# A change to a kernel

A Trainium2 kernel in raw Bass. Each change is traced through the code before it is run; then its result is given, and at the end why.

## The inputs

From the reference program:

~~~python
kernel_name = 'mk_gnn_preln_d1_gnn_r8_d11a39'
_drawn_inputs = setup_inputs
def setup_inputs(seed: int=0):
    np.random.seed(seed)
    _w = jnp.asarray
    def _rec_inputs():
        import jax
        import jax.numpy as jnp
        _gk = jax.random.key(seed)
        x = -0.0005121 + 1.001 * jax.random.normal(jax.random.fold_in(_gk, 1), (6250, 64), jnp.float32)
        src = jax.random.randint(jax.random.fold_in(_gk, 2), (200000,), 0, 6250, jnp.int32)
        dst = jax.random.randint(jax.random.fold_in(_gk, 3), (200000,), 0, 6250, jnp.int32)
        _o = jnp.argsort(dst, stable=True)
        src = src[_o]
        dst = dst[_o]
        edge_type_16 = jax.random.randint(jax.random.fold_in(_gk, 12), (200000,), 0, 16, jnp.int32)
        return (x, src, dst, edge_type_16)
    x, src, dst, edge_type_16 = _rec_inputs()
    def _L0_gnn_setup():
        import jax, jax.numpy as jnp
        import numpy as np
        N_NODES = 6250
        N_EDGES = 100000
        D_IN = 64
        D_OUT = 64
        NUM_RELS = 16
        key = jax.random.key(seed)
        k1, k2, k3, k4, k5 = jax.random.split(key, 5)
        feat = jax.random.normal(k1, (N_NODES, D_IN), dtype=jnp.float32)
        weight = jax.random.normal(k2, (NUM_RELS, D_IN, D_OUT), dtype=jnp.float32) * 0.05
        src = jax.random.randint(k3, (N_EDGES,), 0, N_NODES, dtype=jnp.int32)
        dst = jax.random.randint(k4, (N_EDGES,), 0, N_NODES, dtype=jnp.int32)
        etypes = jax.random.randint(k5, (N_EDGES,), 0, NUM_RELS, dtype=jnp.int32)
        return {'feat': feat, 'weight': weight, 'src': src, 'dst': dst, 'etypes': etypes}
    _L0_gnn_all = _L0_gnn_setup()
    _L0_gnn_in = {k: v for k, v in _L0_gnn_all.items() if k in ('weight',)}
    del _L0_gnn_all
    return {'x': x, 'src': src, 'dst': dst, 'edge_type_16': edge_type_16, 'L0_gnn_weight': _L0_gnn_in['weight']}
def setup_inputs(seed=0):
    import zlib
    import numpy as np
    out = dict(_drawn_inputs(seed))
    spreads = {}
    factors = {}
    for name, (base, spread) in spreads.items():
        noise = np.random.default_rng([zlib.crc32(name.encode()), seed]).standard_normal(out[name].shape)
        drawn = base * np.exp(spread * noise) if base else spread * noise
        out[name] = jnp.asarray(drawn.astype(out[name].dtype))
    for name, factor in factors.items():
        out[name] = (out[name] * factor).astype(out[name].dtype)
    return out
~~~

## The kernel

This version passes the check below. Parts that the changes do not touch are left out, as marked.

~~~python
import itertools
from contextlib import ExitStack
import numpy as np
import concourse.bass as bass
import concourse.mybir as mybir
F32 = mybir.dt.float32
F16 = mybir.dt.float16
BF16 = mybir.dt.bfloat16
I32 = mybir.dt.int32
ALU = mybir.AluOpType
ACT = mybir.ActivationFunctionType
AX = mybir.AxisListType.X
P = 128
EPS = 1e-5
BANK = 512
# ... lines 16 to 19 left out
def gnn_program(nc, x, src, dst, etype, weight, out):
    N, D = x.shape
    E = src.shape[0]
    R = weight.shape[0]
    NT = -(-N // P)
    NLAST = N - (NT - 1) * P
# ... lines 26 to 32 stand in the diff
    NPR, PT = NS // 2, 2 * SJ
    NSA = P
    NSB = NS - NSA
    NGR = NS // GR
    KR, HCH, GB, MB = 22, ((0, 9), (9, SQ)), -(-SQ // 2), 9
    HPART, HRING = max(high - low for low, high in HCH), 3
    SEDGE = SJ * P
    KEYS = R * SW
    S_END = NS * SEDGE
    PJ, PW, PRING, PHOTS = 6, 32, 8, 6
    PEDGE = PJ * P
    NP = -(-(E - S_END) // PEDGE)
    PREST = E - S_END - (NP - 1) * PEDGE
    PFIRST = (PEDGE - PREST) // P
    PSKIP = PEDGE - PREST - PFIRST * P
    tiles_of = lambda m: range(PFIRST if m == NP - 1 else 0, PJ)
    rows_of = lambda m, j: slice(PSKIP if m == NP - 1 and j == PFIRST else 0, P)
    BCR = 2
    PAIRS = -(-NT // 2)
    TRING = 3
    NFULL = N // NT
    NODD = N - NFULL * NT
# ... lines 55 to 86 stand in the diff
        return (k - 1) // 5 + 1 if k < T_PIECES and (k - 1) % 5 == 0 and (k - 1) // 5 + 1 < PAIRS else None
    def product(k):
# ... lines 89 to 94 stand in the diff
    GST = 8
    GS = ET // GST
    GTAIL = ET - GS * GST
    EBFULL = E // (P * P)
    RESTQ = E // P - EBFULL * P
    gbanks = tuple((b, min(b + 4, EB)) for b in range(0, EB, 4))
    PALL = sum(len(tiles_of(m)) for m in range(NP))
    before = lambda m: m * PJ
    marks, starts, now = [], [], 0.0
    for i, (n, c) in enumerate(STREAM):
        if c == 0:
            starts.append(now)
        now += 0.1
# ... lines 108 to 130 stand in the diff
    due = 0.0
    for i in range(FETCHES):
        at = FIRST + (LAST - FIRST) * i / FETCHES
        four = i - len(tile_time)
        spills = four < NGR and starts[2 * four + 1] <= at or len(tile_time) == PALL
        at = max(at, starts[2 * four + 1]) if spills else at
        mark = min((mark for mark in marks if mark[0] >= due), default=marks[-1], key=lambda mark: abs(mark[0] - at))
        due = mark[0] + LEAST
        fetches.append((mark, four if spills else None))
        if not spills:
            tile_time.append(max(at, mark[0]))
    place = [min(n for n in range(NPR) if starts[n] >= tile_time[before(m) + len(tiles_of(m)) - 1] + 1.4 + LANDED or n == NPR - 1)
             for m in range(NP)]
    sums_in = [[m for m in range(NP) if place[m] == n] for n in range(NPR)]
    batch = [place[m] // 2 for m in range(NP)]
    batches = [[m for m in range(NP) if batch[m] == k] for k in range(NPR // 2 + 1)]
    adds_of = lambda k: GR * (k >= 1) + len(batches[k])
    added_by = lambda k: sum(adds_of(i) for i in range(k + 1))
    def target_bank(k):
        return ps[(7, 5)[k % 2]]
    def sum_place(m):
        at = GR * SW + batches[batch[m]].index(m) * PW
        return slice(at, at + PW)
    assert GR == 4 and GR * SW + max(len(ms) for ms in batches) * PW <= BANK and max(len(ms) for ms in sums_in) <= len(sum_at)
# ... lines 155 to 161 stand in the diff
    rel_dram = nc.dram_tensor("rel_dram", [NPR * SQ, P], F16).ap()
    ctx = ExitStack()
    sb = lambda name, shape, dt=F32: ctx.enter_context(nc.sbuf_tensor(name, shape, dt))
    sem = lambda name: ctx.enter_context(nc.semaphore(name))
    with ctx:
# ... lines 167 to 174 left out
        hT = sb("hT", [P, 2, P])
        row_idx = sb("row_idx", [P, PJ, NP], I32)
        key_p = sb("key_p", [P, PJ, NP])
        vals = sb("vals", [P, NS, SJ, 4], F16)
# ... lines 179 to 182 left out
        spill_rank = sb("spill_rank", [P, NPR, PT])
        spill_hot = sb("spill_hot", [P, SJ, 2 * XC], F16)
# ... lines 185 to 190 left out
        win_x = sb("win_x", [P, 2, GR * SW])
        iota_own = sb("iota_own", [P, GR * SW])
# ... lines 193 to 195 left out
        iota_key = sb("iota_key", [P, R * SW], F16)
# ... lines 197 to 199 left out
        node_id = sb("node_id", [P, SK])
# ... lines 201 to 204 left out
        base_row = sb("base_row", [1, NS + NP], I32)
# ... lines 206 to 214 left out
        HOTC = HRING * SK * HPART * P // 2
# ... lines 216 to 220 left out
        at = 0
# ... lines 222 to 232 left out
        U2 = BCR * SQ * P // 2 + MB * ROW + GR * KEYS + PT * CAP // 2
# ... lines 234 to 239 left out
        agg = u2[:, a0:a0 + GR * KEYS].rearrange("p (s c) -> p s c", s=GR)
        a0 += GR * KEYS
        slot_hot = u2[:, a0:a0 + PT * CAP // 2].bitcast(F16).rearrange("p (j z) -> p j z", j=SJ)
        u3 = sb("u3", [P, TRING * 2 * RD])
        t_out = u3[:, :].rearrange("p (k t c) -> p k t c", k=TRING, t=2)
# ... lines 245 to 251 left out
        ps = [ctx.enter_context(nc.psum_tensor(f"ps{i}", [P, BANK], F32)) for i in range(8)]
# ... lines 253 to 264 left out
        s_tpc, s_tev = sem("s_tpc"), sem("s_tev")
        s_tw = [sem(f"s_tw{k}") for k in range(TRING)]
        s_ranges, s_ranked, s_slots, s_vals, s_z, s_zev, s_relT, s_relrow = (
            sem(f"s_{n}") for n in ("ranges", "ranked", "slots", "vals", "z", "zev", "relT", "relrow"))
# ... lines 269 to 280 left out
        s_out = [sem("s_out_sp"), sem("s_out_act")]
        s_gpad, s_gld, s_gprep, s_gT, s_gE = (sem(f"s_{n}") for n in ("gpad", "gld", "gprep", "gT", "gE"))
        s_gix, s_goh, s_gmm, s_gadd = (sem(f"s_{n}") for n in ("gix", "goh", "gmm", "gadd"))
        s_gg = [sem(f"s_gg{k}") for k in range(GST)]
# ... lines 285 to 300 stand in the diff
            with eng.If(over > 0):
                general(eng)
            if otherwise:
                with eng.Else():
                    otherwise(eng)
        OB = 8
        out_groups = [(a, min(a + OB, NT)) for a in range(0, NT, OB)]
        def store_out(eng, which):
            n = 0
            for g, (a, b) in enumerate(out_groups):
# ... lines 311 to 313 left out
                there = out[0:NFULL * NT, :].rearrange("(p t) d -> p t d", t=NT)
                for low, high in ((0, EVEN), (EVEN, NFULL)):
                    eng.dma_start(there[low:high, a:b, :], res[low:high, a:b, :]).then_inc(s_out[which], 16)
                    n += 16
                there = min(b, NODD)
                if there > a:
                    eng.dma_start(out[NFULL * NT + a:NFULL * NT + there, :].rearrange("(o t) d -> o t d", o=1),
                                  res[NFULL:P, a:there, :]).then_inc(s_out[which], 16)
# ... lines 322 to 325 left out
        def _(sp):
            def load_x(c):
                a, b = CH[c]
                there = x[0:NFULL * NT, :].rearrange("(p t) d -> p t d", t=NT)
                for low, high in ((0, EVEN), (EVEN, NFULL)):
                    sp.dma_start(x_sb[low:high, a:b, :], there[low:high, a:b, :]).then_inc(s_x[c], 16)
                if a < NODD:
                    there = min(b, NODD)
                    sp.dma_start(x_sb[NFULL:P, a:there, :],
                                 x[NFULL * NT + a:NFULL * NT + there, :].rearrange("(o t) d -> o t d", o=1)).then_inc(s_x[c], 16)
# ... lines 336 to 358 left out
            sp.dma_start(base_row[:, NS:].rearrange("o (s u) -> o s u", u=1), base_p[0:NP, :]).then_inc(s_row_p, 16)
            for g in range(2, NPR):
# ... lines 361 to 363 left out
                if g == ROW_AT:
                    sp.wait_ge(s_tev, T_PIECES)
# ... lines 366 to 370 left out
                if g == KEY_TURN_AT:
                    sp.wait_ge(s_base_b, 1)
                    sp.dma_start(base_row[:, NSA:NS].rearrange("o (s u) -> o s u", u=1), base_b[0:NSB, :]).then_inc(s_row_b, 16)
            def general(sp):
                sp.wait_ge(s_gpad, 3)
                for arr, name in ((src, "src"), (etype, "typ"), (dst, "dst")):
                    there = g_nat[name].bitcast(I32).rearrange("q (b p) -> q b p", p=P)
# ... lines 378 to 386 left out
        def _(pool):
# ... lines 388 to 422 left out
            pool.wait_ge(s_tev, PIECES)
# ... lines 424 to 439 left out
            for m in range(NP):
# ... lines 441 to 443 left out
                for j in tiles_of(m):
                    while fetches[0][1] is not None:
# ... lines 446 to 472 left out
        def _(act):
# ... lines 474 to 476 left out
            for arr, name, s in ((src, "src_p", s_src_p), (etype, "typ_p", s_typ_p), (dst, "dst_p", s_dst_p)):
                there = arr[S_END:S_END + (NP - 1) * PEDGE].rearrange("(s f) -> s f", s=NP - 1)
                for low, high in ((0, PEVEN), (PEVEN, NP - 1)):
                    act.dma_start(nat[name][low:high, :].bitcast(I32), there[low:high, :]).then_inc(s, 16)
                act.dma_start(nat[name][NP - 1:NP, :].bitcast(I32), arr[E - PEDGE:E].rearrange("(s f) -> s f", s=1)).then_inc(s, 16)
# ... lines 482 to 488 left out
            def take_turned(n):
                which, a, b = n // 2, n % 2 * 4, (4, SJ)[n % 2]
                act.wait_ge(s_turn_s, n + 1)
                seen = ps[6 + n % 2][:, 0:(b - a) * NSA].rearrange("p (j s) -> p s j", s=NSA)
                to = vals[:, 0:NSA, a:b, (0, 1, 3)[which]]
                act.copy(to, seen).then_inc(s_turned_s, 1)
            def take_piece(k):
                act.wait_ge(s_tpc, k + 1)
# ... lines 497 to 513 stand in the diff
                        act.dma_start(rows, t_out[:, i % TRING, 0:n, :]).then_inc(s_tw[i % TRING], 16)
            def take_z(g):
                act.wait_ge(s_z, g + 1)
                if g >= 3:
                    act.wait_ge(s_khot, (g - 2) * SQ)
                    act.wait_ge(s_relT, g - 2)
                for a in range(2):
                    rows = slice(a * CAP, (a + 1) * CAP)
                    act.copy(z_sb[rows, g % 3, :, :].rearrange("p v q -> p (v q)"),
                             ps[6][rows, a * 2 * SQ:(a + 1) * 2 * SQ]).then_inc(s_zev, 1)
            def take_rel(g):
                act.wait_ge(s_relT, g + 1)
                if g >= 2:
                    act.wait_ge(s_rel[g % 2], 16 * (g // 2))
                act.copy(rel_row[:, g % 2, :], ps[6][0:SQ, 0:P]).then_inc(s_relrow, 1)
            def take_spilled(g):
                act.wait_ge(s_xz, g + 1)
                w = g // 2
                if w >= 2:
                    act.wait_ge(s_xwin, w - 1)
                act.copy(spill_z[:, w % 2, :], ps[6][:, 480:488]).then_inc(s_xzev, 1)
            def take_last(part):
                act.wait_ge(s_turn_b, part + 1)
                for i, v in (((0, 0), (1, 1)), ((0, 3),))[part]:
                    seen = ps[6][:, 128 + i * SJ * NSB:128 + (i + 1) * SJ * NSB].rearrange("p (j s) -> p s j", s=NSB)
# ... lines 539 to 547 stand in the diff
                if i == 1:
                    take_turned(4)
                    take_turned(5)
                if i == 4:
                    take_std(1)
                    take_std(2)
                if i == 5:
# ... lines 555 to 560 stand in the diff
                    act.wait_ge(s_gat, u + 1)
                    if u >= MB:
                        last_n, last_b = divmod(u - MB, GB)
                        act.wait_ge(s_agg, last_n * SQ + min(2 * last_b + 2, SQ))
                    width = min(2, SQ - 2 * b)
                    act.copy(msg_s[:, u % MB, 0:width, :].rearrange("p q c -> p (q c)"),
                             ps[gather_bank(u)][:, 0:width * ROW]).then_inc(s_gev, 1)
            def take_sums(n):
                act.wait_ge(s_agg, (n + 1) * SQ)
                g = n // 2
                if g >= 1:
                    act.wait_ge(s_fl, g)
                for a in range(2):
# ... lines 574 to 581 stand in the diff
                    take_spilled(spilled(n, c))
                if c == 2 and n in (TURN_AT, KEY_TURN_AT):
# ... lines 584 to 595 stand in the diff
                    act.wait_ge(s_gT, n + 1)
                    act.copy(g_row[:, a * P:b * P], ps[n % 4][:, 0:(b - a) * P])
                    act.copy(g_key[:, a * P:b * P], ps[4 + n % 4][:, 0:(b - a) * P]).then_inc(s_gE, 1)
            general_if_over(act, general)
            store_out(act, 1)
        @block.vector
        def _(dve):
# ... lines 603 to 644 left out
            step(dve.tensor_scalar(qid_s, rel_s, (SK - 1) / 2, 1.0 / SK, ALU.subtract, ALU.mult))
# ... lines 646 to 648 left out
            step(dve.scalar_tensor_tensor(rel_s, qid_s, float(-SK), rel_s, ALU.mult, ALU.add))
# ... lines 650 to 658 left out
            dve.scalar_tensor_tensor(dst_s, typ_s.bitcast(I32), float(SW), dst_s, ALU.mult, ALU.add).then_inc(s_nat_k, 1)
            def gathered_indices():
                src_p, typ_p, dst_p = (nat[n][0:NP, :] for n in ("src_p", "typ_p", "dst_p"))
                dve.wait_ge(s_dst_p, 48)
                dve.tensor_reduce(min_p[0:NP, :], dst_p.bitcast(I32), AX, ALU.min)
                step(dve.tensor_reduce(max_p[0:NP, :], dst_p.bitcast(I32), AX, ALU.max))
                dve.tensor_scalar(base_p[0:NP, :], min_p[0:NP, :], 0.0, float(N), ALU.max, ALU.min).then_inc(s_base_p, 1)
                dve.scalar_tensor_tensor(excess[0:NP, 1:2], max_p[0:NP, :], float(1 - PW), min_p[0:NP, :], ALU.add, ALU.subtract)
                dve.wait_ge(s_src_p, 48)
                dve.wait_ge(s_typ_p, 48)
                step(dve.scalar_tensor_tensor(typ_p, src_p.bitcast(I32), float(P * R), typ_p.bitcast(I32), ALU.mult, ALU.add))
                step(dve.tensor_scalar(src_p, src_p.bitcast(I32), float(NT // 2), 1.0 / NT, ALU.subtract, ALU.mult))
                step(dve.tensor_scalar(src_p, src_p, ROUND, ROUND, ALU.add, ALU.subtract))
                dve.scalar_tensor_tensor(typ_p, src_p, float(R - NT * P * R), typ_p, ALU.mult, ALU.add)
                step(dve.tensor_scalar(dst_p, dst_p.bitcast(I32), min_p[0:NP, :], None, ALU.subtract))
                dve.nop(nofuse=True).then_inc(s_nat_p, 1)
            def sort_ranges(g):
                if g == 0:
                    dve.wait_ge(s_const, 8)
                    dve.wait_ge(s_turned_s, 2)
                else:
                    dve.wait_ge(s_vals, g)
                    dve.wait_ge(s_ranked, g)
                qids = vals[:, 2 * g:2 * g + 2, :, 0:1].rearrange("p s j v -> p (s j) v").to_broadcast([P, PT, SQ])
                dve.tensor_tensor(ranges[:, :, :], qids, repeat(iota_range[:, :], PT), ALU.is_equal).then_inc(s_ranges, 1)
            def placed(hots, first, ranks, n):
                there = hots[:, :, :].rearrange("p j (a z) -> p a j z", a=2)
# ... lines 686 to 688 left out
            def sort_slots(g):
                dve.wait_ge(s_ranked, g + 1)
                dve.wait_ge(s_ranges, g + 1)
                step(dve.tensor_tensor(ranks[:, :, :], ps[6][:, 0:PT * SQ].rearrange("p (c q) -> p c q", q=SQ), ranges[:, :, :],
                                       ALU.mult))
                step(dve.tensor_reduce(rank[:, :], ranks[:, :, :], AX, ALU.add))
                if g >= 1:
                    dve.wait_ge(s_z, g)
                    dve.wait_ge(s_srank, g)
                placed(slot_hot, 0, rank[:, :], CAP).then_inc(s_slots, 1)
                dve.tensor_scalar(spill_mask[:, :], rank[:, :], float(CAP), None, ALU.is_ge).then_inc(s_mask, 1)
# ... lines 700 to 719 left out
            def sort_values(g):
                if g == 0:
                    dve.wait_ge(s_turned_s, 6)
                else:
                    dve.wait_ge(s_z, g)
                each = ranges[:, :, :].rearrange("p c (o q) -> p c o q", o=1).to_broadcast([P, PT, 2, SQ])
                mine = vals[:, 2 * g:2 * g + 2, :, 1::2].rearrange("p s j (v o) -> p (s j) v o", o=1)
                dve.tensor_tensor(spreadv[:, :, :, :], each, mine.to_broadcast([P, PT, 2, SQ]), ALU.mult).then_inc(s_vals, 1)
# ... lines 728 to 731 left out
            def last_supers(n):
# ... lines 733 to 749 left out
                if n == KEY_AT:
                    step(dve.tensor_scalar(late_c, late_c.bitcast(I32), min_b[0:NSB, :], 1.0, ALU.subtract, ALU.add))
                    dve.wait_ge(s_typ_b, 16)
                    dve.scalar_tensor_tensor(late_c, late_b.bitcast(I32), float(SW), late_c, ALU.mult, ALU.add).then_inc(s_nat_b, 1)
# ... lines 754 to 787 left out
            def source_hots(n, c):
                b, part, (low, high) = n % BCR, len(HCH) * n + c, HCH[c]
                dve.wait_ge(s_bc[b], 16 * (n // BCR + 1))
                if part >= HRING:
                    last_n, last_c = divmod(part - HRING, len(HCH))
                    dve.wait_ge(s_gat, GB * last_n + -(-HCH[last_c][1] // 2))
                for k in range(SK):
                    there = min(high, (NT - k + SK - 1) // SK)
                    last = dve.tensor_scalar(hot[:, part % HRING, k, 0:(there - low) * P], bc[:, b, low * P:there * P],
                                             node_id[:, k:k + 1], None, ALU.is_equal)
                last.then_inc(s_hot, 1)
            def key_hots(n, low, high):
                dve.wait_ge(s_zev, 2 * (n + 1))
                for q in range(low, high):
                    v = n * SQ + q
                    if v >= KR:
                        dve.wait_ge(s_agg, v - KR + 1)
                    dve.tensor_scalar(khot[:, v % KR, :], iota_key[:, :], z_sb[:, n % 3, 1, q:q + 1], None, ALU.is_equal).then_inc(s_khot, 1)
            def gathered_hots(m):
                if m == 0:
                    dve.wait_ge(s_tev, PIECES)
                    for k in range(TRING):
# ... lines 810 to 814 left out
            def add_sums(k):
                bank = target_bank(k)
                def add(rows, base, width, at):
# ... lines 818 to 820 left out
                    dve.tensor_tensor(here, here, bank[rows, at], ALU.add).then_inc(s_add, 1)
# ... lines 822 to 825 left out
                if (k - 1) * GR == NSA:
                    dve.wait_ge(s_row_b, 16)
                _, bases = nc.values_load_multi_w_load_instructions(
                    base_row[0:1, (k - 1) * GR:k * GR], engines=[dve.engine], min_val=0, max_val=N,
# ... lines 830 to 833 left out
                for i, base in enumerate(bases):
                    add(slice(0, P), base, SW, slice(i * SW, (i + 1) * SW))
                if batches[k]:
                    if batches[k][0] == 0:
                        dve.wait_ge(s_row_p, 16)
                    _, bases = nc.values_load_multi_w_load_instructions(
                        base_row[0:1, NS + batches[k][0]:NS + batches[k][-1] + 1], engines=[dve.engine], min_val=0, max_val=N,
                        skip_runtime_bounds_check_because="the bases are clamped to it where they are made")
# ... lines 842 to 862 stand in the diff
                    if n + 3 < NPR:
                        sort_ranges(n + 3)
                if ahead:
                    source_hots(n + 1, 0)
                if n % 2 == 0 and n >= 4:
# ... lines 868 to 874 stand in the diff
                for m in sums_in[n + 1] if ahead else ():
                    gathered_hots(m)
                if ahead:
                    key_hots(n + 1, KEYS_AT[1], KEYS_AT[2])
                if n % 2 == 1 and n + 2 < NPR:
                    spilled_rows((n + 1) // 2)
                if ahead:
                    key_hots(n + 1, KEYS_AT[2], KEYS_AT[3])
                last_supers(n)
                if n == NPR - 3:
# ... lines 885 to 887 left out
                if n == NPR - 2:
                    dve.wait_ge(s_excessT, 1)
                    step(dve.tensor_reduce(flag[:, :], ps[6][0:1, 0:P], AX, ALU.max))
                    dve.tensor_scalar(flag_int[:, :], flag[:, :], 0.0, None, ALU.max).then_inc(s_flag, 1)
            def last_sums(dve):
                before_last = added[0]
                add_sums(NPR // 2 - 1)
                add_sums(NPR // 2)
                all_added, added[0] = added[0], before_last
                return all_added
            def general(dve):
# ... lines 899 to 909 left out
                with dve.Fori(0, GS + 1) as s:
                    dve.tensor_copy(g_idx[:, :], g_row[:, bass.ts(s, GST)]).then_inc(s_gix, 1)
                    for w in range(NT):
# ... lines 913 to 918 left out
                        dve.tensor_tensor(here, here, ps[0][0:D, 0:P], ALU.add).then_inc(s_gadd, 1)
# ... lines 920 to 922 left out
            for g, (a, b) in enumerate(out_groups):
                dve.wait_ge(s_oT, g + 1)
                for half in range(2):
                    for i in range(a, b, OB // 2):
                        n = min(b - i, OB // 2)
                        bank = ps[g % 4 * 2 + (i - a) // (OB // 2)][:, 0:n * P].rearrange("p (t h d) -> p t h d", h=2, d=D)
                        other = (x_sb, res)[half][:, i:i + n, :]
                        if half:
                            dve.wait_ge(s_half, 2 * g + 1 + (i > a))
                        last = dve.tensor_tensor(res[:, i:i + n, :], bank[:, :, half, :], other, ALU.add)
                        if half == 0:
                            last.then_inc(s_half, 1)
                last.then_inc(s_res, 1)
        @block.tensor
        def _(pe):
# ... lines 938 to 945 stand in the diff
                    if r == 0:
                        pe.wait_ge(s_nat_p, 1)
                    name, a, b = ("typ_p", "dst_p")[r // 2], r % 2 * (PJ // 2), (PJ // 2, PJ)[r % 2]
                    for t in range(a, b):
                        last = pe.transpose(bank[:, (t - a) * NP:(t - a + 1) * NP], nat[name][0:NP, t * P:(t + 1) * P],
                                            ident[0:NP, 0:NP])
# ... lines 952 to 965 stand in the diff
                                     start=True, stop=True)
                last.then_inc(s_tpc, 1)
            def turn_s(n):
                name, a, b = ("qid_s", "rel_s", "dst_s")[n // 2], n % 2 * 4, (4, SJ)[n % 2]
                if n >= 2:
                    pe.wait_ge(s_turned_s, n - 1)
                for j in range(a, b):
                    last = pe.transpose(ps[6 + n % 2][:, (j - a) * NSA:(j - a + 1) * NSA],
                                        nat[name][0:NSA, j * P:(j + 1) * P], ident[0:NSA, 0:NSA])
                last.then_inc(s_turn_s, 1)
            def turn_excess():
                pe.wait_ge(s_excess, 1)
                pe.wait_ge(s_relrow, NPR)
                pe.wait_ge(s_xzev, NGR)
                pe.transpose(ps[6][0:1, 0:P], excess_max[:, :], ident[:, :]).then_inc(s_excessT, 1)
            def turn_last(part):
                pe.wait_ge(s_nat_b, part + 1)
                for i, of in enumerate(((late_c, late_a), (late_c,))[part]):
                    for j in range(SJ):
                        at = 128 + (i * SJ + j) * NSB
                        last = pe.transpose(ps[6][:, at:at + NSB], of[:, j * P:(j + 1) * P], ident[0:NSB, 0:NSB])
                last.then_inc(s_turn_b, 1)
            def sort_ranks(g):
                if g == TURN_AT + 3:
                    pe.wait_ge(s_turned_b, 2)
                if g == KEY_TURN_AT + 3:
                    pe.wait_ge(s_turned_b, 3)
                if g == 0:
                    pe.wait_ge(s_turned_s, 6)
                    pe.wait_ge(s_const, 8)
                pe.wait_ge(s_ranges, g + 1)
                if g >= 1:
                    pe.wait_ge(s_relrow, g)
                if g >= 2:
                    pe.wait_ge(s_xzev, g // 2)
                pe.matmul(ps[6][:, 0:PT * SQ], tri[:, :], ranges[:, :, :].rearrange("p c q -> p (c q)"), start=True, stop=False)
                to = ps[6][:, 0:PT * SQ].rearrange("p (s j q) -> p s j q", s=2, j=SJ)
                of = ranges[:, :, :].rearrange("p (s j) q -> p s j q", j=SJ)
                for j in range(SJ - 1):
                    n = SJ - 1 - j
                    earlier = of[:, :, j:j + 1, :].to_broadcast([P, 2, n, SQ])
                    last = pe.matmul(to[:, :, j + 1:, :], ones[:, :], earlier, start=False, stop=j == SJ - 2)
                last.then_inc(s_ranked, 1)
            def sort_permute(g):
                pe.wait_ge(s_slots, g + 1)
                pe.wait_ge(s_vals, g + 1)
                values = spreadv[:, :, :, :].rearrange("p (a j) v q -> p a j (v q)", j=SJ)
                for j in range(SJ):
                    last = pe.matmul(ps[6][:, 0:4 * SQ].rearrange("p (a c) -> p a c", a=2), slot_hot[:, j, :], values[:, :, j, :],
                                     start=j == 0, stop=j == SJ - 1)
                last.then_inc(s_z, 1)
            def rank_spilled(g):
                pe.wait_ge(s_zev, 2 * (g + 1))
                pe.wait_ge(s_mask, g + 1)
                pe.matmul(ps[6][:, 448:448 + PT], tri[:, :], spill_mask[:, :], start=True, stop=False)
                to = ps[6][:, 448:448 + PT].rearrange("p (s j) -> p s j", j=SJ)
                of = spill_mask[:, :].rearrange("p (s j) -> p s j", j=SJ)
                for j in range(SJ - 1):
                    n = SJ - 1 - j
                    last = pe.matmul(to[:, :, j + 1:], ones[:, :], of[:, :, j:j + 1].to_broadcast([P, 2, n]), start=False,
                                     stop=j == SJ - 2)
                last.then_inc(s_srank, 1)
            def permute_spilled(g):
                pe.wait_ge(s_shot, g + 1)
                pe.wait_ge(s_relrow, g + 1)
                if g >= 2:
                    pe.wait_ge(s_xzev, g // 2)
                at = g % 2 * 2 * XC
                for j in range(SJ):
                    last = pe.matmul(ps[6][at:at + 2 * XC, 480:488].rearrange("p (a v) -> p a v", a=2), spill_hot[:, j, :],
                                     vals[:, 2 * g:2 * g + 2, j, :], start=j == 0, stop=j == SJ - 1)
                last.then_inc(s_xz, 1)
            def sort_turn(g):
# ... lines 1039 to 1047 stand in the diff
                        turn_s(n)
                if i == 1:
                    pe.wait_ge(s_nat_k, 1)
                    turn_s(4)
                    turn_s(5)
                if i == 3:
                    sort_ranks(0)
                if i == 5:
                    sort_permute(0)
                if i == 6:
                    rank_spilled(0)
                    sort_turn(0)
                if i == 11:
# ... lines 1061 to 1068 stand in the diff
                    part = len(HCH) * n + (q >= HCH[1][0])
                    at = q - HCH[part % 2][0]
                    if at == 0:
                        pe.wait_ge(s_hot, part + 1)
                    if q % 2 == 0 and gather_before(u) >= 0:
                        pe.wait_ge(s_gev, gather_before(u) + 1)
                    there = ps[gather_bank(u)][:, q % 2 * ROW:(q % 2 + 1) * ROW]
                    blocks = range(q * SK, min(q * SK + SK, NT))
# ... lines 1077 to 1080 left out
                    for t in blocks:
                        last = pe.matmul(there, hot[:, part % HRING, t - q * SK, at * P:(at + 1) * P], parts[:, t, :],
# ... lines 1083 to 1085 left out
            def sum_sorted(n, c):
                if n >= 1 and c == 0:
                    pe.wait_ge(s_aev, 2 * n)
                def sums(q, part, half, keys=slice(0, KEYS)):
                    u, v = n * GB + q // 2, n * SQ + q
                    for a in range(2):
                        rows = slice(a * CAP, (a + 1) * CAP)
                        last = pe.matmul(ps[3 + a][half * D:(half + 1) * D, keys], msg_s[rows, u % MB, q % 2, part * D:(part + 1) * D],
                                         khot[rows, v % KR, keys], start=q == 0 and part < 2, stop=(q, part) == (SQ - 1, 2))
                    return last
                for b in banks_of(n, c):
                    both = range(2 * b, min(2 * b + 2, SQ))
                    pe.wait_ge(s_gev, n * GB + b + 1)
# ... lines 1099 to 1108 left out
            def weigh(g):
                k = g + 1
                pe.wait_ge(s_aev, (g + 1) * GR)
# ... lines 1112 to 1115 left out
                for r in range(R):
                    half, first = r % 2, r < 2
                    last = pe.matmul(target_bank(k)[half * D:(half + 1) * D, 0:GR * SW], w_cat[:, r, :], agg[:, :, r * SW:(r + 1) * SW],
                                     start=first, stop=r >= R - 2)
                    if r == R // 2 - 1:
                        last.then_inc(s_mid_fl, 1)
                        pe.matmul(target_bank(k)[0:D, 0:GR * SW], msg_x[:, g % 2, :], win_x[:, g % 2, :], start=False, stop=False)
                last.then_inc(s_fl, 1)
            def sum_gathered(m):
# ... lines 1125 to 1127 left out
                    pe.wait_ge(s_add, added_by(batch[m] - 2))
                tiles = tiles_of(m)
                for j in tiles:
                    rows, half = rows_of(m, j), j % 2
# ... lines 1132 to 1142 stand in the diff
                if spilled(n, c):
# ... lines 1144 to 1165 stand in the diff
            sum_sorted(*STREAM[-1])
            weigh(NGR - 1)
            def general(pe):
                pe.wait_ge(s_gprep, 1)
                for n, (a, b) in enumerate(gbanks):
                    for name, bank in (("row", ps[n % 4]), ("dstf", ps[4 + n % 4])):
                        for k in range(a, b):
                            last = pe.transpose(bank[:, (k - a) * P:(k - a + 1) * P], g_nat[name][:, k * P:(k + 1) * P], ident[:, :])
                    last.then_inc(s_gT, 1)
                pe.wait_ge(s_gE, len(gbanks))
                def supertile(s, tiles):
# ... lines 1177 to 1179 left out
                    with pe.Fori(0, NT) as w:
                        pe.wait_ge(s_goh, s * NT + w + 1)
                        for k in range(tiles):
                            rows = EREM if tiles < GST and k == tiles - 1 else P
                            last = pe.matmul(ps[0][0:D, 0:P], g_msg[0:rows, k, :], g_hot[0:rows, k, :],
# ... lines 1185 to 1191 left out
            for g, (a, b) in enumerate(out_groups):
                if g >= 4:
                    pe.wait_ge(s_res, g - 3)
                for t in range(a, b):
                    bank, i = ps[g % 4 * 2 + (t - a) // (OB // 2)], (t - a) % (OB // 2)
                    last = pe.transpose(bank[:, i * P:(i + 1) * P], accT[:, t:t + (P - 1) * NT + 1:NT], ident[:, :])
# ... lines 1198 to 1210 left out
~~~

## The check

Each version is built for the chip and then run in the instruction-level simulator with its race detector on. The run must end, and the outputs must be finite and agree with the reference within bounds. A version can fail by a data race, a semaphore race, a deadlock, NaN or inf, wrong values, a read of memory that it has not written, or a refusal by the build. The simulator fills memory that was never written with NaN and refuses most reads of bytes that still belong to an earlier tile.

## Change 1, to the kernel above

~~~diff
--- before.py
+++ after.py
@@ -26,7 +26,7 @@
     ROW = 3 * D
     RD = R * D
     assert 2 * D == P and RD == 2 * BANK
-    NS, SJ, SQ, SK, SW, GR = 140, 7, 17, 3, 32, 4
+    NS, SJ, SQ, SK, SW, GR = 136, 7, 17, 3, 32, 4
     CAP = P // 2
     XC = P // GR
     assert XC == SW
@@ -55,32 +55,23 @@
     EVEN, PEVEN = NFULL // 16 * 16, (NP - 1) // 16 * 16
     assert NS % GR == 0 and SQ * SK >= NT and NP <= P and NSA < NS and 3 * SEDGE <= NT * D and NFULL == P - 1 and PSKIP in (0, 32, 64, 96)
     ROUND = 1.5 * 2.0 ** 23
-    EARLY, SLOTS = 16, 50
     T_PIECES = 1 + 5 * (PAIRS - 1) + 2 * (NT - 2 * (PAIRS - 1))
     PIECES = T_PIECES + 4
-    E_PIECES = 1 + 5 * EARLY
-    T_PAIRS = -(-(PIECES - E_PIECES) // SLOTS)
-    CHUNKS = [((0, 2), (2, 4), (4, 6), (6, 8), (8, GB)) if n < T_PAIRS else ((0, 3), (3, 6), (6, GB)) for n in range(NPR)]
-    STREAM = [(n, c) for n in range(NPR) for c in range(len(CHUNKS[n]))]
-    weigh_at = [1 if n >= T_PAIRS else 4 for n in range(NPR)]
+    CHUNKS = ((0, 3), (3, 6), (6, GB))
+    STREAM = [(n, c) for n in range(NPR) for c in range(len(CHUNKS))]
+    weigh_at = 1
     sum_at = (0, 0, 1, 2)
-    def sort_pair(n, c, ahead, first, rest):
-        if n == 0:
-            return first.get(c)
-        return n + ahead if n + ahead < NPR and c == rest else None
-    permuted = lambda n, c: sort_pair(n, c, 2, {0: 1, 2: 2}, 0)
-    turned = lambda n, c: sort_pair(n, c, 2, {1: 1, 3: 2}, 1)
-    spilled = lambda n, c: sort_pair(n, c, 2, {4: 2}, 2)
-    ranked = lambda n, c: sort_pair(n, c, 3, {4: 3}, 2)
-    spilled_late = lambda n, c: 1 if (n, c) == (0, 1) else None
-    ranked_early = lambda n, c: 2 if (n, c) == (0, 2) else None
+    def sort_pair(n, c, ahead, at):
+        return n + ahead if n + ahead < NPR and c == at else None
+    permuted = lambda n, c: sort_pair(n, c, 2, 0)
+    turned = lambda n, c: sort_pair(n, c, 2, 1)
+    spilled = lambda n, c: sort_pair(n, c, 2, 2)
+    ranked = lambda n, c: sort_pair(n, c, 3, 2)
     def banks_of(n, c):
-        return range(*CHUNKS[n][c])
+        return range(*CHUNKS[c])
     def ranges_of(n, c):
-        a, b = CHUNKS[n][c]
+        a, b = CHUNKS[c]
         return range(2 * a, min(2 * b, SQ))
-    def pieces(n, c, some):
-        return [k for k in (E_PIECES + SLOTS * n + 10 * c + r for r in some) if n < T_PAIRS and k < PIECES]
     def turns(k):
         if k == 0:
             return 0
@@ -89,6 +80,10 @@
         i = (k - 1) // 5
         return i, k - 1 - 5 * i - (i + 1 < PAIRS)
     turned_by = lambda i: 0 if i == 0 else 1 + 5 * (i - 1)
+    def piece_bank(k):
+        return k - T_PIECES if k >= T_PIECES else 4 + turns(k) % 2 if turns(k) is not None else product(k)[1]
+    def piece_before(k):
+        return max((j for j in range(k) if piece_bank(j) == piece_bank(k)), default=-1)
     ET = -(-E // P)
     EREM = E - (ET - 1) * P
     EB = -(-ET // P)
@@ -108,23 +103,22 @@
         for b in banks_of(n, c):
             now += 0.082 * SK * min(2, SQ - 2 * b)
             marks.append((now, "gat", n * GB + b + 1))
-        now += 0.5 * len(pieces(n, c, range(10)))
         if i:
             now += 0.14
             last_n, last_c = STREAM[i - 1]
             for b in banks_of(last_n, last_c):
                 now += 0.214 * (3 if 2 * b + 1 < SQ else 1.5)
                 marks.append((now, "agg", last_n * SQ + min(2 * b + 2, SQ)))
-        now += 0.72 * (c == 0 and n > T_PAIRS)
+        now += 0.72 * (c == 0 and n > 0)
         for us, job, which in ((0.22, permuted, "z"), (0.4, turned, "relT"), (0.31, spilled, "xz"), (0.45, ranked, "ranked")):
             if job(n, c) is not None:
                 now += us
                 marks.append((now, which, job(n, c) + 1))
-        if n >= 2 and n % 2 == 0 and c == weigh_at[n]:
+        if n >= 2 and n % 2 == 0 and c == weigh_at:
             marks += [(now + 0.95, "mid", n // 2), (now + 1.9, "fl", n // 2)]
             now += 1.9
     starts.append(now)
-    FIRST, LAST, LANDED, LEAST = starts[T_PAIRS] - 6.0, now - 24.0, 5.0, 1.0
+    FIRST, LAST, LANDED, LEAST = 0.0, now - 24.0, 5.0, 1.0
     marks.sort()
     FETCHES = PALL + NGR
     fetches, tile_time = [], []
@@ -155,7 +149,7 @@
     assert 128 + 2 * SJ * NSB <= 448
     ROW_AT, RANGE_AT, SOURCE_AT, TURN_AT, KEY_LOAD_AT, WINDOW_AT, KEY_AT, KEY_TURN_AT, RELATION_AT = 6, 7, 8, 12, 16, 20, 21, 26, 30
     def gather_bank(u):
-        return u % 2 if u < T_PAIRS * GB else (u - T_PAIRS * GB) % 3
+        return u % 3
     def gather_before(u):
         return max((v for v in range(max(0, u - 3), u) if gather_bank(v) == gather_bank(u)), default=-1)
     table = nc.dram_tensor("table", [NT * P * R, D], F32).ap()
@@ -285,16 +279,6 @@
         t_writes = lambda k: len(range(k, PAIRS, TRING))
         blocks_of = lambda i: min(2, NT - 2 * i)
         fetched = lambda m: sum(len(tiles_of(k)) for k in range(m % PRING, m + 1, PRING))
-        def piece_slot(k):
-            if k >= T_PIECES:
-                return (2, 7, 5)[(k - T_PIECES) % 3]
-            return 2 if turns(k) is not None else (7, 5)[product(k)[1] % 2]
-        def piece_bank(k):
-            if k >= E_PIECES:
-                return ps[piece_slot(k)]
-            return ps[4 + turns(k) % 2] if turns(k) is not None else ps[product(k)[1]]
-        def piece_before(k):
-            return max((j for j in range(E_PIECES, k) if piece_slot(j) == piece_slot(k)), default=-1)
         def general_if_over(eng, general, otherwise=None):
             eng.wait_ge(s_flag, 1)
             over = eng.value_load(flag_int[0:1, 0:1], min_val=0, max_val=E)
@@ -497,17 +481,17 @@
                 if k >= T_PIECES:
                     r = k - T_PIECES
                     there, a, b = (row_idx, key_p)[r // 2], r % 2 * (PJ // 2), (PJ // 2, PJ)[r % 2]
-                    act.copy(there[:, a:b, :], piece_bank(k)[:, 0:(b - a) * NP].rearrange("p (j s) -> p j s", s=NP)).then_inc(s_tev, 1)
+                    act.copy(there[:, a:b, :], ps[piece_bank(k)][:, 0:(b - a) * NP].rearrange("p (j s) -> p j s", s=NP)).then_inc(s_tev, 1)
                 elif turns(k) is not None:
                     i = turns(k)
-                    act.copy(hT[0:D * blocks_of(i), i % 2, :], piece_bank(k)[0:D * blocks_of(i), 0:P]).then_inc(s_tev, 1)
+                    act.copy(hT[0:D * blocks_of(i), i % 2, :], ps[piece_bank(k)][0:D * blocks_of(i), 0:P]).then_inc(s_tev, 1)
                 else:
                     i, j = product(k)
                     n = blocks_of(i)
                     if j == 0 and i >= TRING:
                         act.wait_ge(s_tw[i % TRING], 16 * (i // TRING))
                     half, t = j // n, j % n
-                    act.copy(t_out[:, i % TRING, t, half * BANK:(half + 1) * BANK], piece_bank(k)[:, :]).then_inc(s_tev, 1)
+                    act.copy(t_out[:, i % TRING, t, half * BANK:(half + 1) * BANK], ps[piece_bank(k)][:, :]).then_inc(s_tev, 1)
                     if j == 2 * n - 1:
                         act.wait_ge(s_tev, k + 1)
                         rows = table[:, :].rearrange("(t p r) d -> p t (r d)", t=NT, r=R)[:, 2 * i:2 * i + n, :]
@@ -539,9 +523,9 @@
                     act.copy(vals[:, NSA:, :, v], seen).then_inc(s_turned_b, 1)
             take_std(0)
             take_piece(0)
-            for i in range(EARLY):
-                for j in range(5):
-                    take_piece(1 + 5 * i + j)
+            for i in range(PAIRS + 1):
+                for k in range(1 + 5 * i, min(6 + 5 * i, PIECES)):
+                    take_piece(k)
                 if i == 0:
                     for n in range(4):
                         take_turned(n)
@@ -555,6 +539,12 @@
                     take_z(0)
                 if i == 6:
                     take_rel(0)
+                if i == 18:
+                    take_z(1)
+                if i == 19:
+                    take_rel(1)
+                if i == 22:
+                    take_spilled(1)
             def take_messages(n, c):
                 for b in banks_of(n, c):
                     u = n * GB + b
@@ -574,8 +564,6 @@
                     act.copy(agg[:, n % 2 * 2 + a, :], ps[3 + a][:, :]).then_inc(s_aev, 1)
             for n, c in STREAM:
                 take_messages(n, c)
-                for k in pieces(n, c, range(6)):
-                    take_piece(k)
                 if turned(n, c):
                     take_rel(turned(n, c))
                 if spilled(n, c) and spilled(n, c) % 2 == 1:
@@ -584,12 +572,8 @@
                     take_last((TURN_AT, KEY_TURN_AT).index(n))
                 if c == 0 and n >= 1:
                     take_sums(n - 1)
-                for k in pieces(n, c, range(6, 10)):
-                    take_piece(k)
                 if permuted(n, c):
                     take_z(permuted(n, c))
-                if spilled_late(n, c):
-                    take_spilled(spilled_late(n, c))
             take_sums(NPR - 1)
             def general(act):
                 for n, (a, b) in enumerate(gbanks):
@@ -842,21 +826,18 @@
                     for m, base in zip(batches[k], bases):
                         add(slice(0 if len(tiles_of(m)) > 1 else tiles_of(m)[0] % 2 * D, P), base, PW, sum_place(m))
             dve.wait_ge(s_turn_s, 6)
-            source_hots(0, 0)
-            key_hots(0, 0, 6)
-            source_hots(0, 1)
             sort_slots(1)
             sort_values(1)
             sort_ranges(2)
-            key_hots(0, 6, SQ)
+            source_hots(0, 0)
+            key_hots(0, 0, 8)
+            source_hots(0, 1)
             sort_spilled(1)
+            gathered_indices()
+            key_hots(0, 8, SQ)
             spilled_rows(0)
-            sort_slots(2)
-            sort_values(2)
-            sort_ranges(3)
-            gathered_indices()
             for n in range(NPR):
-                ahead, sorting = n + 1 < NPR, n >= 1 and n + 2 < NPR
+                ahead, sorting = n + 1 < NPR, n + 2 < NPR
                 if sorting:
                     sort_slots(n + 2)
                     sort_values(n + 2)
@@ -868,7 +849,7 @@
                     add_sums(n // 2 - 1)
                 if ahead:
                     key_hots(n + 1, KEYS_AT[0], KEYS_AT[1])
-                if n + 2 < NPR:
+                if sorting:
                     sort_spilled(n + 2)
                 if ahead:
                     source_hots(n + 1, 1)
@@ -938,8 +919,8 @@
             pe.wait_ge(s_id, 2)
             pe.wait_ge(s_wc, 1)
             def piece(k):
-                bank = piece_bank(k)
-                if k >= E_PIECES and piece_before(k) >= 0:
+                bank = ps[piece_bank(k)]
+                if piece_before(k) >= 0:
                     pe.wait_ge(s_tev, piece_before(k) + 1)
                 if k >= T_PIECES:
                     r = k - T_PIECES
@@ -952,14 +933,12 @@
                 elif turns(k) is not None:
                     i = turns(k)
                     n = blocks_of(i)
-                    if k < E_PIECES and i >= 2:
-                        pe.wait_ge(s_tev, turned_by(i - 2) + 1)
                     pe.wait_ge(s_h, chunk_of(2 * i + n - 1) + 1)
                     last = pe.transpose(bank[0:n * D, 0:P], h_sb[:, 2 * i:2 * i + n, :].rearrange("p t d -> p (t d)"), ident[:, :])
                 else:
                     i, j = product(k)
                     n = blocks_of(i)
-                    pe.wait_ge(s_tev, max(turned_by(i) + 1, k - 4 if k < E_PIECES else 0))
+                    pe.wait_ge(s_tev, turned_by(i) + 1)
                     half, t = j // n, j % n
                     last = pe.matmul(bank[:, :], hT[t * D:(t + 1) * D, i % 2, :],
                                      w_cat[t * D:(t + 1) * D, half * R // 2:(half + 1) * R // 2, :].rearrange("i r o -> i (r o)"),
@@ -1039,9 +1018,9 @@
                 pe.wait_ge(s_zev, 2 * (g + 1))
                 pe.transpose(ps[6][0:SQ, 0:P], z_sb[:, g % 3, 0, :], ident[:, :]).then_inc(s_relT, 1)
             piece(0)
-            for i in range(EARLY):
-                for j in range(5):
-                    piece(1 + 5 * i + j)
+            for i in range(PAIRS + 1):
+                for k in range(1 + 5 * i, min(6 + 5 * i, PIECES)):
+                    piece(k)
                 if i == 0:
                     pe.wait_ge(s_nat_q, 1)
                     for n in range(4):
@@ -1061,8 +1040,17 @@
                     permute_spilled(0)
                 if i == 12:
                     sort_ranks(1)
+                if i == 18:
+                    sort_permute(1)
+                if i == 19:
+                    rank_spilled(1)
+                    sort_turn(1)
+                if i == 22:
+                    permute_spilled(1)
+                if i == 23:
+                    sort_ranks(2)
             def gather(n, c):
-                if n == T_PAIRS and c == 0:
+                if n == 0 and c == 0:
                     pe.wait_ge(s_tev, PIECES)
                 for q in ranges_of(n, c):
                     u = n * GB + q // 2
@@ -1132,11 +1120,8 @@
                     last = pe.matmul(target_bank(batch[m])[half * D:(half + 1) * D, sum_place(m)], msg_p[rows, m % PRING, j, :],
                                      hot_p[rows, m % PHOTS, j, :], start=j < tiles[0] + 2, stop=j >= PJ - 2)
                 last.then_inc(s_sump, 1)
-            pe.wait_ge(s_tev, E_PIECES)
             for i, (n, c) in enumerate(STREAM):
                 gather(n, c)
-                for k in pieces(n, c, range(6)):
-                    piece(k)
                 if turned(n, c):
                     rank_spilled(turned(n, c))
                     sort_turn(turned(n, c))
@@ -1144,22 +1129,16 @@
                     permute_spilled(spilled(n, c))
                 if c == 2 and n in (TURN_AT, KEY_TURN_AT):
                     turn_last((TURN_AT, KEY_TURN_AT).index(n))
-                if ranked_early(n, c):
-                    sort_ranks(ranked_early(n, c))
                 if i:
                     sum_sorted(*STREAM[i - 1])
-                for k in pieces(n, c, range(6, 10)):
-                    piece(k)
                 for m, at in zip(sums_in[n], sum_at):
                     if c == at:
                         sum_gathered(m)
                 if permuted(n, c):
                     sort_permute(permuted(n, c))
-                if spilled_late(n, c):
-                    permute_spilled(spilled_late(n, c))
                 if ranked(n, c):
                     sort_ranks(ranked(n, c))
-                if n >= 2 and n % 2 == 0 and c == weigh_at[n]:
+                if n >= 2 and n % 2 == 0 and c == weigh_at:
                     weigh(n // 2 - 1)
                 if n == NPR - 2 and c == 1:
                     turn_excess()
~~~

### Trace

1. The hunks in order.
   - Constants: `NS` 140→136. `EARLY`, `SLOTS`, `E_PIECES`, `T_PAIRS` and `pieces` go, `CHUNKS` is uniform with three chunks, and `weigh_at` is 1.
   - New `piece_bank` and `piece_before`, the first returning bank numbers (PSUM 0..5).
   - Fetch clock: no time for pieces, `FIRST` is 0.0.
   - `gather_bank` is u % 3 (banks 0..2). The old piece slots are removed.
   - ACT: `ps[piece_bank(k)]`, a loop over `PAIRS + 1`, and added `take_z(1)`, `take_rel(1)`, `take_spilled(1)`. The stream's pieces go.
   - DVE: preamble reordered, `sorting` starts at n = 0.
   - PE: `piece` waits changed, early loop extended with the sort work of pair 1 and `sort_ranks(2)`, stream trimmed, and `gather(0,0)` waits for `s_tev`.

2. Shapes. NT = 49, NPR = 68, NGR = 34, NSB = 8. S_END = 136·896 = 121856, leaving 78144 edges. NP = ceil(78144/768) = 102 and PREST = 78144 − 101·768 = 576. PFIRST = 192//128 = 1 and PSKIP = 64, which the assert admits. The last row loads `arr[E - PEDGE:E]` and skips 192 edges. The row before ends at 121856 + 77568 = 199424 = E − 576, so no edge is lost or counted twice. PEVEN is 96 and the three DMAs still give `s_dst_p` 48. A key piece fills 3·102 = 306 of 512 columns.

3. Does the last gathered block still start and stop its groups? Tiles are 1..5. `start=j < tiles[0] + 2` starts j = 1 (upper half) and j = 2 (lower), and `stop=j >= PJ - 2` stops 4 and 5. `rows_of(101, 1)` is 64..127. The halves lie in different quadrants, so neither start clears the other's bits (the Trainium skill's PSUM page makes clearing per bank and quadrant). `add` takes both halves since there are five tiles. Closed.

4. Piece coverage. T_PIECES = 1 + 120 + 2 = 123 and PIECES = 127. Trip i = 0 gives 1..5, i = 24 gives 121..125, and i = 25 gives 126. With `piece(0)`, PE and ACT both cover 0..126 in the same order.

5. Piece banks. k = 2..5 use 0..3; k = 1, 6, 11 use 5, 4, 5; k = 121 and 122 have j = 0, 1 and use 0, 1; k = 123..126 use 0..3. `piece_before`: 7→2, 11→1, 121→117, 123→121, 124→122, 125→119, 126→120. The wait `s_tev >= piece_before(k) + 1` means that bank was copied out, because ACT alone increments `s_tev`, in piece order. For products it equals the old `k - 4`. `hT[:, i % 2]` is overwritten for turn i after `s_tpc >= k + 1`; products of i − 2 are earlier PE matmuls, which the TensorE page says complete in order. Closed.

6. Handing banks to the stream. `gather(0, 0)` waits `s_tev, PIECES`, so banks 0..5 are all copied out before gathers write 0..2 or sums write 3 and 4. u = 3 reuses bank 0 and waits `s_gev >= 1`. ACT reads `ps[gather_bank(u)]` by the same function. Bank 7 was last used by `turn_s`, and `sort_ranks(0)` waited `s_turned_s, 6`. Closed.

7. Can the added early sort work deadlock? PE at i = 12 runs `sort_ranks(1)`. DVE then passes `sort_slots(1)` (`s_ranked` 2, `s_z` 1, `s_srank` 1, all from i ≤ 12), `sort_values(1)` and `sort_ranges(2)`. PE i = 18 `sort_permute(1)` needs `s_slots` 2 and `s_vals` 2: met. ACT i = 18 `take_z(1)` needs `s_z` 2: met. PE i = 19 `rank_spilled(1)` needs `s_zev` 4 and `s_mask` 2: met. ACT `take_rel(1)` needs `s_relT` 2, and its g ≥ 2 wait does not apply.

8. PE i = 22 `permute_spilled(1)` needs `s_shot` 2. DVE reaches `sort_spilled(1)` after `source_hots(0, 0)`, `key_hots(0, 0, 8)` and `source_hots(0, 1)`. Parts 0 and 1 are below HRING, v ≤ 7 is below KR = 22, and `s_zev` 2 comes from pair 0. `s_bc[0]` must come without pieces past 80: the old DVE gave `s_hot` 1, which old `gather(0, 0)` needed before piece 81. Hence no dependence on late pieces exists there. PE i = 23 `sort_ranks(2)` needs `s_ranges` 3, `s_relrow` 2 and `s_xzev` 1, the last from ACT i = 22. No cycle.

9. Key pieces: k = 123 waits `s_nat_p`, given by `gathered_indices()`, which follows `sort_spilled(1)`, whose PE producers are at or before i = 19. `spilled_rows(0)` follows; its body is partly left out, and its evident source is `take_spilled(1)` at ACT i = 22. Neither sits behind a late piece that needs it.

10. Bank 6 bytes. `sort_turn(1)` writes 0:128 of rows 0..16 after `take_z(1)` (`s_zev` 4). `permute_spilled(1)` writes 480:488 on rows 64..127 after `s_relrow` 2. Pair 0's rows 0..63 there survive `sort_ranks(1)`, which clears bits, not data, and writes columns 0:238. `sort_ranks(2)` waits `s_xzev` 1. `spill_mask` is rewritten by `sort_slots(2)` only after `s_srank` 2. Closed.

11. Stream at n = 0. `permuted(0,0)` = 2 needs `s_slots` 3; DVE n = 0 now runs `sort_slots(2)` with `s_ranked` 3 from i = 23. (0,1) does `rank_spilled(2)`, (0,2) `permute_spilled(2)` and `sort_ranks(3)`. These are the relations of n ≥ 1 shifted down. `key_hots(1, q)` waits `s_agg >= q - 4`, the same offset as for later n. ACT's `take_rel(2)` waits `s_rel[0]` 16, and `take_z(3)` at (1,0) waits `s_khot` 17: both earlier work. Middle and end: g = 67 is permuted at n = 65, `take_spilled(67)` makes `s_xzev` 34 = NGR, and `turn_excess` at (66,1) passes.

12. Does `FIRST = 0.0` put a sum in batch 0? DVE's first add is `add_sums(1)` at n = 4, so batch 0 is never added. starts[1] = 0.3 + 4.182 + 0.28 + 3.852 + 1.38 ≈ 9.99. The whole clock is about 910, so the fetch step is about 885/645 ≈ 1.37. m = 0 ends near 6.9, and 6.9 + 6.4 = 13.3 > 9.99. Its place is 2, batch 1. `gathered_hots(0)` runs at DVE n = 1, after the pieces. Closed.

13. Places per pair: a block takes about 8.7, a pair about 13.4, so one or two per n. The last tile near now − 24, plus 6.4, precedes starts[67] ≈ now − 11, so n = 67 gets about one. That is under `len(sum_at)` = 4, and batches stay far below 12. The spill fetch of four = 0 comes after starts[1], before `weigh(0)` at (2,1). A mark always precedes the place it feeds.

14. Memory: `row_idx` and `key_p` grow 96 bytes each; `vals` shrinks 224 and `spill_rank` 112. `nat` of the p edges and `h_sb` now die before the stream rather than inside it, so no new overlap of lifetimes arises in the unions. Late supers: 128 + 2·7·8 = 240 ≤ 448, and `(k - 1) * GR == NSA` still hits at k = 33.

15. Weighing: no fault followed from any step. The riskiest access is `gather(0, 0)` and the sums taking over banks 0..4, closed by `pe.wait_ge(s_tev, PIECES)`; next is the batch-0 question, closed by the arithmetic of step 12. The remaining risk is in left-out lines of SP, Pool and `spilled_rows`. The forecast is a pass.

Verdict before the run: it passes the check (chance of passing: 84 in 100).

### Result

The version deadlocked.

~~~text
DeadlockException: Deadlock detected!
simulate(): machine quiescent with 11 timeline(s) still parked — deadlock:
  Core 0: PE waits for PL, PL waits for PE.
  The program has branches, so an instruction said to be still to come may never run.
  Core 0: PE is stuck at I-27249 (EventSemaphore, just before kernel.py:1106): s_gx1 (Sem161) is 176 and must be >= 192. PL I-2451 (DMACopy, kernel.py:420) would add 16, but comes 2 instructions after I-2448, where PL is stuck; 5 more instructions would add to it.
  Core 0: PL is stuck at I-2448 (EventSemaphore, just before kernel.py:420): s_mid_fl (Sem180) is 23 and must be >= 24. PE I-27257 (Matmult, kernel.py:1106) would add 1, but comes 8 instructions after I-27249, where PE is stuck; 10 more instructions would add to it.
  Core 0: SP is stuck at I-328 (DMACopy, kernel.py:331): s_relrow (Sem149) is 51 and must be >= 52. ACT I-5672 (TensorCopy, kernel.py:512) would add 1, but comes 25 instructions after I-5635, where ACT is stuck; 16 more instructions would add to it.
  Core 0: DVE is stuck at 
~~~

## Trying a fix

PE stops likely in `weigh(23)`: `s_gx1` is 176, eleven odd groups, and 192 needs group 23. PL's fetch for it waits `s_mid_fl` 24, which that weigh would give. The DVE entry is cut. `NS` 136 makes 611 + 34 = 645 fetches over about 880, a step of 1.365. After a mark, `due = mark[0] + LEAST` skips to one at least 1.0 later; over two steady pairs (26.818) the marks then admit only 19 fetches, one per 1.41. Each loses about 0.047. Near fetch 458, when `at` passes starts[47], the lag is about 21.5, reaching the mid mark about 21.7 after starts[47]. Spills are chosen by `at`, not by the lagging mark. Choosing by `due` would leave the last tiles late as well, so the repair must restore the mark rate: a `LEAST` of 0.9 admits 22.

~~~diff
--- before.py
+++ after.py
@@ -119,5 +119,5 @@
             now += 1.9
     starts.append(now)
-    FIRST, LAST, LANDED, LEAST = 0.0, now - 24.0, 5.0, 1.0
+    FIRST, LAST, LANDED, LEAST = 0.0, now - 24.0, 5.0, 0.9
     marks.sort()
     FETCHES = PALL + NGR
~~~

With 22 usable marks per 26.818 the spacing can fall to 1.22, below the 1.365 step, so lag stays bounded and each spill fetch follows starts[2 * four + 1] closely, long before its weigh. The last tiles near 880 plus 6.4 precede starts[67] near 893. Places shift earlier, with one or two blocks per pair, under four. Left-out Pool waits and a race at the end of the stream, which the deadlock may have hidden, remain the risk; a pass is likely. Chance of passing: 85 in 100.

The patched version passed the check.

The pass confirms that using more of the same marks, through a smaller minimum gap, removes the circular wait, and the patch cures it for this schedule; the patched version was not run on a chip. It gives up a tenth of the minimum gap between fetch marks and keeps the rest of the change. The run does not test each count by itself. `spills` still reads `at`, and nothing asserts that a spill mark precedes its weigh; an assert there would guard the next change.

## Why change 1 failed

The rule comes from code and message: a fetch's mark must precede the consumer of that fetch, because Pool waits for the mark in its own order and PE cannot raise a mark that lies behind its wait.

Before the change, `NS` 140 protected these lines: 583 + 35 = 618 fetches, a step near 1.46, stayed under the rate that a `LEAST` of 1.0 allows. A chip would hang too, since these semaphore waits can never be met.

The trace in hindsight. Step 13 went wrong: "A mark always precedes the place it feeds." `place` is computed from `tile_time`, which only non-spill fetches enter. Spill fetches get a mark from the lagging `due` chain with nothing comparing it to `weigh`. The step tested only four = 0, before any large lag exists.

Its claim that the last tile, near now − 24, lands before `starts[67]` also used the ideal time: at `LEAST` 1.0 the lag at the end is about 30, so the last marks fall at the end of the list, and n = 67 gets more than the one block that the step gives it. Places are chosen no later than `NPR - 1`, so that fallback would not have guarded them.

Step 12 had the needed demand, a fetch step of 1.37, but took it as attainable; walking the marks with a `LEAST` of 1.0 over two steady pairs gives one fetch per 1.41, so it is not.

Step 11 checked the sort and sum relations of the middle and the end, and step 15 put the remaining risk in left-out lines; neither followed the middle spill fetches. Step 5 has a harmless slip: its wait equals `k - 4` for the products up to 120 that wait on an earlier use of their bank, but for k = 121 and 122 it is `k - 3`, which is the wait that those two need. The patched version changes only the gap that step 12 should have tested.

To carry over. When a change moves work into a build-time fetch schedule with a minimum gap, compare the demanded rate with the rate the discrete marks allow. Then check at middle trips that every fetch's mark precedes its consumer, including fetches whose deadline is not derived from the chosen mark.
